# A change to a kernel

A Trainium2 kernel in raw Bass. Each change is traced through the code before it is run; then its result is given, and at the end why.

## The kernel

This version passes the check below. Parts that the changes do not touch are left out, as marked.

~~~python
from contextlib import ExitStack
import numpy as np
import concourse.bass as bass
from concourse import mybir
F32 = mybir.dt.float32
F32R = mybir.dt.float32r
I32 = mybir.dt.int32
ALU = mybir.AluOpType
ACT = mybir.ActivationFunctionType
AX_X = mybir.AxisListType.X
P = 128
C = 64
IMGS = 32
T = 1024
PAIRS = IMGS // 2
G = 2
GROUPS = PAIRS // G
CH = 512
NCH = T // CH
TB = T // P
IC = 16
E = 8
# ... lines 23 to 25 left out
CH_UNITS = 2 * EP * 2
US = G * CH_UNITS
VW = P + 2
LN_EPS = 1e-5
ATT_EPS = 1e-6
LNS = 4
# ... lines 32 to 41 left out
B_IM, B_OUT, G1, B1, G2, B2, B1E, B2E = 0, 1, 2, 3, 4, 5, 8, 16
NREP = 6
NSEL = 2 * EP
NORMS = 2 * TB
FAR = 1e30
# ... lines 47 to 62 stand in the diff
    with ExitStack() as ctx:
        def sb(name, shape, dt=F32):
            return ctx.enter_context(nc.sbuf_tensor(name, shape, dt))
        def sem(name):
            return ctx.enter_context(nc.semaphore(name))
        def sems(name):
            return [sem(f"{name}{g}") for g in range(G)]
        W = sb("W", [P, NW])
        X = sb("X", [P, G, T])
        XB = sb("XB", [P, 2, G, T])
        XN = sb("XN", [P, G, T])
# ... lines 74 to 81 stand in the diff
        RZ = sb("RZ", [P, G, TB, HEADS])
        SM = sb("SM", [P, 4, G, NORMS])
        H = sb("H", [P, 2, 2, CH])
        ACC = sb("ACC", [P, G, 2, T])
        TM = sb("TM", [P, 2, CH])
        CW = sb("CW", [P, 2, CH])
        WMC = sb("WMC", [P, P])
        W2C = sb("W2C", [P, C])
        W1G = sb("W1G", [P, HID])
# ... lines 91 to 94 left out
        REP = sb("REP", [P, NREP + NSEL, P], F32R)
        ST = sb("ST", [P, G, 32])
        def psum(name, columns):
            return ctx.enter_context(nc.psum_tensor(name, [P, columns], F32))
        R = [psum(f"R{s}", T) for s in range(G)]
        HP = [psum(f"HP{e}", CH) for e in range(2)]
        YC = [psum(f"YC{k}", CH) for k in range(2)]
        def w(name, rows=slice(0, P)):
            a, n = COLS[name]
            return W[rows, a:a + n]
        def col(k, rows=slice(0, P)):
# ... lines 106 to 108 left out
        def half(c):
            return slice(c * CH, (c + 1) * CH)
        def token_blocks(c):
            return slice(c * TB // NCH, (c + 1) * TB // NCH)
        def img(k):
            return slice(k * C, (k + 1) * C)
        Q = [BIG[:, s, 0, :] for s in range(G)]
        K = [BIG[:, s, 1, :] for s in range(G)]
        V = [BIG[:, s, 2:4, :].rearrange("p a t -> p (a t)")[:, 0:TB * VW].rearrange("p (j c) -> p j c", c=VW)
             for s in range(G)]
        U = [[BIG[:, s, k, :] for k in range(2)] for s in range(G)]
        HA = [[BIG[:, s, 2 + k, :] for k in range(2)] for s in range(G)]
# ... lines 121 to 133 left out
        im_act = sem("im_act")
        hl_high = sem("hl_high")
        hl_done = sem("hl_done")
        rep_ps = sem("rep_ps")
# ... lines 138 to 140 left out
        oc_act = sem("oc_act")
# ... lines 142 to 170 left out
        x2_done = sem("x2_done")
        xf_done = sem("xf_done")
        sp_high = sem("sp_high")
        sp_low = sem("sp_low")
        s_in = sems("s_in")
        gate_ps = sem("gate_ps")
        lg_done = sem("lg_done")
        lg_shifted = sem("lg_shifted")
        gate_exp = sem("gate_exp")
        cw_done = sem("cw_done")
        cwt_ps = sem("cwt_ps")
        cwt_done = sem("cwt_done")
# ... lines 183 to 186 left out
        cwb_done = sem("cwb_done")
        y_ps = sem("y_ps")
        comb_done = sem("comb_done")
        acc_done = sem("acc_done")
        fin_ps = sem("fin_ps")
        fin_done = sem("fin_done")
        out_done = sems("out_done")
# ... lines 194 to 199 stand in the diff
            if c is None:
                return (n - 1) * G + s + 1
            return ((n - 1) * G + s) * NCH + c + 1
        LAST = NCH - 1
        def unit(u):
            return u // CH_UNITS, u // (2 * EP) % 2, u // 2 % EP, u % 2
        ADDS = US // EP * (EP - 1)
# ... lines 207 to 232 stand in the diff
            sp.dma_start(W[:, :], wpack).then_inc(w_in, 16)
            sp.dma_start(BIG[:, 0, 0, :], w1e).then_inc(w_in, 16)
            sp.dma_start(BIG[:, 0, 1:3, :].rearrange("p a t -> p (a t)")[:, 0:(NREP + NSEL) * P],
# ... lines 236 to 242 stand in the diff
                        for k in range(2):
                            sp.dma_start(U[s][k][0:C, :], XN[img(k), s, :]).then_inc(u_in[s], 16)
                            sp.dma_start(U[s][k][C:P, :], T2[img(k), s, :]).then_inc(u_in[s], 16)
                def next_input():
                    if isinstance(a, int) and a == GROUPS - 1:
                        return
                    for s in range(G):
                        sp.wait_ge(xs_done, nth(a + 1, s))
                        sp.dma_start(X[:, s, :], xd[a * G + G + s]).then_inc(x_in[s], 16)
                def expert_input():
                    for s in range(G):
                        sp.wait_ge(sp_low, nth(a + 1, s, LAST))
                        for k in range(2):
                            sp.dma_start(S[0:C, par, s, k, :].bitcast(F32), XN[img(k), s, :])\
                                .then_inc(s_in[s], 16)
                            sp.dma_start(S[C:P, par, s, k, :].bitcast(F32), T2[img(k), s, :])\
                                .then_inc(s_in[s], 16)
                def gate_weights():
                    sp.wait_ge(cwt_done, a + 1)
                    for s in range(G):
                        for part in range(2):
                            sp.dma_start(CT[16 * part:16 * part + 16, par, s, :].bitcast(F32),
                                         CHL[:, s, part, :]).then_inc(ct_in[s], 16)
# ... lines 266 to 277 stand in the diff
        def _(pe):
            mm = nc.tensor.matmul
            pe.wait_ge(w_in, 48)
            mm(R[0][:, 0:P], w("wm_t"), w("center"), start=True, stop=True)
# ... lines 282 to 291 stand in the diff
                        pe.wait_ge(gn_done, nth(a + 1, s))
                        mm(R[s][0:C, half(c)], w("wim"), XN[:, s, half(c)], start=True, stop=True).then_inc(im_ps, 1)
                def replicate(n):
# ... lines 295 to 305 stand in the diff
                        for h in range(2):
                            for k in range(2):
                                last = mm(R[s][img(k), half(c)], w("ow")[:, C * h:C * h + C],
                                          BIG[:, s, 2 * k + h, half(c)], start=(h == 0), stop=(h == 1))
                        last.then_inc(oc_ps, 1)
                def blocks(c):
                    return range(c * TB // NCH, (c + 1) * TB // NCH)
                def tokens(s, c, src):
                    for j in blocks(c):
                        last = nc.tensor.transpose(R[s][:, P * j:P * j + P], src[:, s, P * j:P * j + P], w("ident"))
                    return last
# ... lines 317 to 322 stand in the diff
                        pe.wait_ge(ln_tok, nth(a * LNS + k, s, c))
                        tokens(s, c, T1).then_inc(ln_back, 1)
                def query():
                    for s, c in PIECES:
                        pe.wait_ge(xb_part, nth(a + 1, s, c))
                        mm(R[s][:, half(c)], w("wq"), XN[:, s, half(c)], start=True, stop=True).then_inc(qk_ps, 1)
                def by_token(s, c, src, weights):
                    for j in blocks(c):
                        last = mm(R[s][:, P * j:P * j + P], src[:, s, P * j:P * j + P], weights,
                                  start=True, stop=True)
                    return last
                def key():
# ... lines 335 to 337 left out
                def value():
# ... lines 339 to 341 left out
                def key_value():
                    for s in range(G):
                        pe.wait_ge(v_done, nth(a + 1, s, LAST))
                        pe.wait_ge(ones_set, nth(a + 1, s))
                        for j in range(TB):
                            last = mm(R[s][:, 0:VW], K[s][:, P * j:P * j + P], V[s][:, j, :],
                                      start=(j == 0), stop=(j == TB - 1))
                        last.then_inc(kv_ps, 1)
                def denominator():
                    for s in range(G):
                        pe.wait_ge(kv_done, nth(a + 1, s))
                        for j in range(TB):
                            last = mm(R[s][:, HEADS * j:HEADS * j + HEADS], Q[s][:, P * j:P * j + P], KS[:, s, :],
                                      start=True, stop=True)
                        last.then_inc(den_ps, 1)
                def numerator():
                    for s, c in PIECES:
                        if c == 0:
                            pe.wait_ge(den_eps, nth(a + 1, s))
                        for j in blocks(c):
                            last = mm(R[s][:, P * j:P * j + P], Q[s][:, P * j:P * j + P], KVM[:, s, :],
                                      start=True, stop=True)
                        last.then_inc(num_ps, 1)
                def attended():
# ... lines 366 to 368 left out
                def message():
                    for s, c in PIECES:
                        pe.wait_ge(att_done, nth(a + 1, s, c))
                        by_token(s, c, T1, WMC[:, :]).then_inc(ln_ps, 1)
# ... lines 373 to 380 left out
                def hidden_out():
                    for s, c in PIECES:
                        pe.wait_ge(h_done, nth(a * 2 + 2, s, c))
                        for k in range(2):
                            last = mm(R[s][img(k), half(c)], W2C[:, :], HA[s][k][:, half(c)],
                                      start=True, stop=True)
                        last.then_inc(y2_ps, 1)
                def tokens_3():
                    for s, c in PIECES:
                        pe.wait_ge(y2_done, nth(a + 1, s, c))
                        tokens(s, c, T1).then_inc(ln_ps, 1)
# ... lines 392 to 397 stand in the diff
                        pe.wait_ge(xf_done, nth(a + 1, s, c))
                        for j in blocks(c):
                            last = mm(R[s][:, 2 * E * j:2 * E * (j + 1)], T1[:, s, P * j:P * j + P], w("gw"),
                                      start=True, stop=True)
                        if c == LAST:
# ... lines 403 to 410 stand in the diff
                    if u % CH_UNITS == 0:
                        pe.wait_ge(s_in[s], g * 64 + 64)
                    for e in range(2):
                        ex = 2 * ep + e
                        mm(HP[e][:, :], WEH[:, ex, :], S[:, p, s, k, half(c)], start=True, stop=False)
                        mm(HP[e][:, :], WEL[:, ex, :], S[:, p, s, k, half(c)], start=False, stop=True)\
                            .then_inc(l1_ps, 1)
                def gate_weights(u):
                    s, k, ep, c = unit(u)
                    if u % CH_UNITS == 0:
                        pe.wait_ge(ct_in[s], b * 32 + 32)
                    if u >= 2 or not (isinstance(b, int) and b == 0):
                        pe.wait_ge(comb_done, b * US + u - 1)
                    mm(YC[u % 2][:, :], REP[:, NREP + k * EP + ep, :], CT[:, 1 - par, s, half(c)],
                       start=True, stop=True).then_inc(cwb_ps, 1)
                def expert(u):
                    s, k, ep, c = unit(u)
                    if u == 0:
                        gate_weights(0)
                    pe.wait_ge(gelu_done, (b * US + u + 1) * 2)
                    if u + 1 < US:
                        hidden_layers(b, 1 - par, u + 1)
                        gate_weights(u + 1)
                    pe.wait_ge(cwb_done, b * US + u + 1)
                    for e in range(2):
                        ex = 2 * ep + e
                        last = mm(YC[u % 2][img(e), :], w("w2e")[:, C * ex:C * ex + C], H[:, u % 2, e, :],
                                  start=True, stop=True)
                    last.then_inc(y_ps, 1)
# ... lines 440 to 454 stand in the diff
                    "low_1": lambda: replicate(4), "high_1": lambda: replicate(5),
                    "conv_out": conv_out, "centre_1": centre_1,
                    "features_1": lambda: features(1),
                    "query": query, "key": key, "value": value, "key_value": key_value,
                    "denominator": denominator, "numerator": numerator, "attended": attended,
                    "message": message, "features_2": lambda: features(2),
                    "hidden_0": lambda: hidden(0), "hidden_1": lambda: hidden(1),
                    "hidden_out": hidden_out, "tokens_3": tokens_3,
                    "features_3": lambda: features(3), "centre_4": centre_4,
# ... lines 464 to 471 stand in the diff
            act.wait_ge(w_in, 48)
# ... lines 473 to 480 stand in the diff
                        f(T1[0:32, s, half(c)], R[s][0:32, half(c)], ACT.Relu, bias=col(B_IM, slice(0, 32)))
                        f(T1[32:64, s, half(c)], R[s][32:64, half(c)], ACT.Tanh, bias=BT[32:64, :], scale=0.5)\
                            .then_inc(im_act, 1)
                def info(k):
                    for s, c in PIECES:
                        act.wait_ge(rep_ps, nth(a * NREP + 3 * k + 1, s, c))
                        f(T2[:, s, half(c)], R[s][:, half(c)], ACT.Copy).then_inc(ir_done, 1)
                def conv_out():
                    for s, c in PIECES:
                        act.wait_ge(oc_ps, nth(a + 1, s, c))
                        f(T1[:, s, half(c)], R[s][:, half(c)], ACT.Relu, bias=col(B_OUT), scale=0.5).then_inc(oc_act, 1)
                def square(k):
                    for s, c in PIECES:
                        act.wait_ge(ln_ps, nth(a * LNS + k, s, c))
                        f(T2[:, s, half(c)], R[s][:, half(c)], ACT.Square).then_inc(ln_sq, 1)
                def features_1():
# ... lines 497 to 504 stand in the diff
                    for s, c in PIECES:
                        act.wait_ge(xf_done, nth(a + 1, s, c))
                        f(XR[:, s, half(c)], T1[:, s, half(c)], ACT.Copy).then_inc(sp_high, 1)
                def copy_out(ready, n, dst, done):
# ... lines 509 to 511 left out
                def exponential(n):
                    for s, c in PIECES:
                        act.wait_ge(qk_ps, nth(a * 2 + n, s, c))
                        f(T1[:, s, half(c)], R[s][:, half(c)], ACT.Exp).then_inc(qk_exp, 1)
                def value():
# ... lines 517 to 524 left out
                def exponential_of_gates():
                    act.wait_ge(lg_shifted, a + 1)
                    f(gt(1), gt(0), ACT.Exp).then_inc(gate_exp, 1)
                def gelu(g, u):
                    ep = unit(u)[2]
                    for e in range(2):
                        act.wait_ge(l1_ps, (g * US + u) * 2 + e + 1)
                        f(H[:, u % 2, e, :], HP[e][:, :], ACT.Gelu, bias=col(B1E + 2 * ep + e))\
                            .then_inc(gelu_done, 1)
                def gate_weights(u):
                    if u >= 2 or not (isinstance(b, int) and b == 0):
                        act.wait_ge(comb_done, b * US + u - 1)
                    act.wait_ge(cwb_ps, b * US + u + 1)
                    f(CW[:, u % 2, :], YC[u % 2][:, :], ACT.Copy).then_inc(cwb_done, 1)
                def expert(u):
                    if u == 0:
                        gate_weights(0)
# ... lines 542 to 548 stand in the diff
                    "attended": lambda: copy_out(att_ps, a + 1, T1, att_done),
                    "message": lambda: square(2),
                    "features_2": lambda: copy_out(ln_back, a * LNS + 2, T2, msg_norm),
                    "hidden_0": lambda: hidden(0), "hidden_1": lambda: hidden(1),
                    "hidden_out": lambda: copy_out(y2_ps, a + 1, T1, y2_done),
# ... lines 554 to 565 stand in the diff
                        nc.gpsimd.tensor_tensor(XB[:, par, s, :], XB[:, par, s, :], X[:, s, :], ALU.add)\
                            .then_inc(xs_done, 1)
                def expert(u):
                    s, k, ep, c = unit(u)
                    if ep:
# ... lines 571 to 578 stand in the diff
            dve.wait_ge(w_in, 48)
            raw = BIG[:, 0, 0, :].rearrange("p (e h) -> p e h", h=HID)
            v.tensor_copy(WEH[:, :, :], raw).then_inc(dve_prep, 1)
            v.tensor_copy(REP[:, :, :], BIG[:, 0, 1:3, :].rearrange("p a t -> p (a t)")
# ... lines 583 to 585 left out
            v.tensor_scalar(W1G[:, :], w("w1"), col(G1), None, ALU.mult).then_inc(dve_prep, 1)
            dve.wait_ge(prep_pe, 1)
            v.tensor_copy(WMC[:, :], R[0][:, 0:P]).then_inc(dve_prep, 1)
            v.tensor_copy(W2C[:, :], R[0][:, CH:CH + C]).then_inc(dve_prep, 1)
            v.tensor_copy(BH[:, :], R[1][:, 0:1]).then_inc(dve_prep, 1)
# ... lines 591 to 603 stand in the diff
                    for _ in range(3):
                        link(v.tensor_tensor(t, y, y, ALU.mult))
                        link(v.tensor_tensor(t, t, hz, ALU.mult))
                        link(v.scalar_tensor_tensor(out=y, in0=t, scalar=-1.5, in1=y, op0=ALU.add, op1=ALU.mult))
                def channel_stats():
                    for s in range(G):
                        dve.wait_ge(x_in[s], a * 16 + 16)
                        for c in range(NCH):
                            ins = v.bn_stats(ST[:, s, 6 * c:6 * c + 6], X[:, s, half(c)])
                        ins.then_inc(gn_part, 1)
# ... lines 614 to 617 left out
                def group_stats():
# ... lines 619 to 623 left out
                    for s in range(G):
                        dve.wait_ge(gn_dev, nth(a + 1, s))
                        v.scalar_tensor_tensor(out=SM[:, 0, s, 0:1], in0=ST[:, s, 14:15], scalar=ST[:, s, 14:15],
                                               in1=R[s][:, 1:2], op0=ALU.mult, op1=ALU.add).then_inc(gn_var, 1)
                    dve.wait_ge(gn_var, nth(a + 1, G - 1))
                    link(v.tensor_scalar(SM[:, 1, :, 0:1], SM[:, 0, :, 0:1], LN_EPS, 0.5, ALU.add, ALU.mult))
# ... lines 630 to 644 stand in the diff
                        if h == 0:
                            dve.wait_ge(ir_done, nth(a * 2 + k + 1, s, c))
                        dve.wait_ge(rep_ps, nth(a * NREP + 3 * k + h + 2, s, c))
                        v.scalar_tensor_tensor(out=BIG[:, s, 2 * k + h, half(c)], in0=R[s][:, half(c)], scalar=1.0,
                                               in1=T2[:, s, half(c)], op0=ALU.add, op1=ALU.mult)\
                            .then_inc(prod_done, 1)
                def conv_out():
                    for s, c in PIECES:
                        dve.wait_ge(oc_act, nth(a + 1, s, c))
# ... lines 654 to 657 left out
                def norms(t):
                    return t.rearrange("p (n c) -> p n c", c=C)
                def some_norms(c):
                    return slice(c * NORMS // NCH, (c + 1) * NORMS // NCH)
                def squares(k):
                    for s, c in PIECES:
                        dve.wait_ge(ln_sq, nth(a * LNS + k, s, c))
                        v.reduce_sum(SM[:, 0, s, some_norms(c)], norms(T2[:, s, half(c)]), AX_X).then_inc(ln_stat, 1)
                def rstd(k):
                    dve.wait_ge(ln_stat, nth(a * LNS + k, G - 1, LAST))
# ... lines 668 to 674 stand in the diff
                                        SM[:, 3, s, some_norms(c)].unsqueeze(2)
                                        .broadcast_to([P, NORMS // NCH, C]), ALU.mult).then_inc(ln_tok, 1)
                def elu_plus_one(n, dst):
                    for s, c in PIECES:
                        dve.wait_ge(qk_exp, nth(a * 2 + n, s, c))
                        v.tensor_scalar(T1[:, s, half(c)], T1[:, s, half(c)], 1.0, None, ALU.min).then_inc(qk_min, 1)
                    for s, c in PIECES:
                        dve.wait_ge(qk_min, nth(a * 2 + n, s, c))
                        v.scalar_tensor_tensor(out=dst[s][:, half(c)], in0=R[s][:, half(c)], scalar=0.0, in1=T1[:, s, half(c)],
                                               op0=ALU.max, op1=ALU.add).then_inc(qk_done, 1)
                def key_value():
# ... lines 686 to 691 left out
                def denominator():
                    for s in range(G):
                        dve.wait_ge(den_ps, nth(a + 1, s))
                        v.tensor_scalar(RZ[:, s, :, :], R[s][:, 0:TB * HEADS].rearrange("p (j h) -> p j h", h=HEADS),
                                        ATT_EPS, None, ALU.add).then_inc(den_eps, 1)
                    for s in range(G):
                        dve.wait_ge(den_eps, nth(a + 1, s))
                        v.reciprocal(RZ[:, s, :, :], RZ[:, s, :, :]).then_inc(den_done, 1)
                def numerator():
                    for s, c in PIECES:
# ... lines 702 to 704 left out
                        v.tensor_tensor(T2[:, s, half(c)].rearrange("p (h d) -> p h d", d=HD),
                                        R[s][:, half(c)].rearrange("p (h d) -> p h d", d=HD),
                                        RZ[:, s, token_blocks(c), :].rearrange("p j h -> p (j h)").unsqueeze(2)
                                        .broadcast_to([P, TB * HEADS // NCH, HD]), ALU.mult).then_inc(msg_done, 1)
                def features_3():
                    for s, c in PIECES:
                        if c == 0:
                            dve.wait_ge(xs_done, nth(a + 1, s))
                        dve.wait_ge(ln_back, nth(a * LNS + 3, s, c))
                        v.scalar_tensor_tensor(out=XB[:, par, s, half(c)], in0=R[s][:, half(c)], scalar=col(G2),
                                               in1=XB[:, par, s, half(c)], op0=ALU.mult, op1=ALU.add)\
                            .then_inc(x2_done, 1)
                def features_4():
                    for s, c in PIECES:
# ... lines 719 to 765 stand in the diff
                    ins.then_inc(ct_high, 1)
                    dve.wait_ge(ct_high, a + 1)
                    for s in range(G):
                        ins = v.tensor_tensor(CHL[:, s, 1, :], R[s][:, 0:P], CHL[:, s, 0, :], ALU.subtract)
# ... lines 770 to 776 stand in the diff
                    dst = TM[:, u % 2, :] if ep else ACC[:, s, k, half(c)]
                    v.scalar_tensor_tensor(out=dst, in0=YC[u % 2][:, :], scalar=col(B2E + ep), in1=CW[:, u % 2, :],
# ... lines 779 to 805 stand in the diff
    f = lambda n: np.asarray(inputs[n])
    wp = np.zeros((P, NW), np.float32)
    def put(name, a, rows=0, at=0):
        a = np.atleast_2d(a)
        c = COLS[name][0] + at
        wp[rows:rows + a.shape[0], c:c + a.shape[1]] = a
    info, mask, ow = f("L0_conv_info_w"), f("L0_conv_mask_w"), f("L0_conv_out_w")
    wm, w1, w2 = f("L1_attn_Wm"), f("L1_attn_W1"), f("L1_attn_W2")
    centre = np.eye(C, dtype=np.float32) - np.float32(1 / C)
# ... lines 815 to 841 left out
    put("gb", np.broadcast_to(np.tile(f("L1_ffn_gate_b"), 2 * TB), (P, 2 * TB * E)))
# ... lines 843 to 867 left out
~~~

## The check

Each version is built for the chip and then run in the instruction-level simulator with its race detector on. The run must end, and the outputs must be finite and agree with the reference within bounds. A version can fail by a data race, a semaphore race, a deadlock, NaN or inf, wrong values, a read of memory that it has not written, or a refusal by the build. The simulator fills memory that was never written with NaN and refuses most reads of bytes that still belong to an earlier tile. The race detector takes semaphore waits and drains, with what follows from them, as order. Queue order serves between TensorE's matmuls and transposes, except in the row-tile case below; on another engine it does not order a compute instruction's write after an earlier compute instruction's read, whatever the distance. It also counts as data races, when nothing orders them, two engines on one PSUM bank and 32-partition quadrant, reads included; two matmuls from different row tiles of one tiling mode into one bank and quadrant; and two Pool instructions in which different Q7 cores both read or both write the same 16 partitions, the cores being counted from each operand's start partition. A wait on an engine's compute instruction covers its earlier compute instructions. Most reads of SBUF or PSUM bytes last written under another tensor's name are refused, padding included.

## Change 1, to the kernel above

~~~diff
--- before.py
+++ after.py
@@ -47,16 +47,22 @@
 HEADS = P // HD
 RSQRT_GUESS = float(0x5F3759DF - 0x400000 - 0x80000000)
 SCHEDULE = [
-    ("channel_stats", 1), ("group_stats", 1), ("group_norm", 0), ("info_mask", 1), ("info_0", 1),
-    ("low_0", 1), ("high_0", 1), ("info_1", 1), ("low_1", 1), ("high_1", 0), ("conv_out", 1),
-    ("centre_1", 1), ("rstd_1", 1), ("norm_1", 1), ("features_1", 1), ("query", 1), ("key", 1),
-    ("value", 0), ("key_value", 0), ("denominator", 1), ("numerator", 0), ("attended", 0),
-    ("message", 1), ("rstd_2", 1), ("norm_2", 0), ("features_2", 1), ("hidden_0", 0), ("hidden_1", 0),
-    ("hidden_out", 0), ("tokens_3", 1), ("rstd_3", 1), ("norm_3", 1), ("features_3", 1), ("centre_4", 1),
-    ("rstd_4", 1), ("norm_4", 1), ("features_4", 1), ("gates", 1), ("gate_exp", 1), ("finish_0", 0),
-    ("choose_1", 1), ("choose_2", 1), ("gate_rows", 1), ("first_unit", 0), ("finish_1", 0),
+    ("channel_stats", 1), ("gates", 1), ("group_stats", 0), ("gate_exp", 1), ("group_norm", 0),
+    ("choose_1", 1), ("info_mask", 1), ("choose_2", 1), ("gate_rows", 0),
+    ("info_0", 1), ("low_0", 1), ("first_unit", 0), ("high_0", 1), ("info_1", 1), ("low_1", 1), ("high_1", 0),
+    ("conv_out", 1), ("finish_1", 0),
+    ("centre_1", 1), ("rstd_1", 1), ("norm_1_0", 0), ("norm_1_1", 1), ("features_1", 1), ("query", 1),
+    ("key", 1), ("value", 0), ("key_value", 0), ("denominator", 1), ("numerator", 0), ("attended", 0),
+    ("message", 1), ("rstd_2", 1), ("norm_2_0", 0), ("norm_2_1", 1), ("features_2", 1), ("hidden_0", 0),
+    ("hidden_1", 0), ("hidden_out", 1), ("tokens_3", 1), ("rstd_3", 1), ("norm_3_0", 0), ("norm_3_1", 1),
+    ("features_3", 1), ("finish_0", 0), ("centre_4", 1), ("rstd_4", 1), ("norm_4_0", 0), ("norm_4_1", 1),
+    ("features_4", 1),
 ]
+CHAIN_STEPS = (1 + LNS) * 11
+ROUTER_STEPS = 14
+ROUTER = ("gates", "gate_exp", "choose_1", "choose_2", "gate_rows", "first_unit")
 assert sum(n for _, n in SCHEDULE) == US
+TAIL = sum(n for _, n in SCHEDULE[:[name for name, _ in SCHEDULE].index("first_unit")])
 def build(nc, x, wpack, w1e, reps, out):
     xd = x.rearrange("(n two) c t -> n (two c) t", two=2)
     od = out.rearrange("(n two) c t -> n (two c) t", two=2)
@@ -74,8 +80,10 @@
         T1 = sb("T1", [P, G, T])
         T2 = sb("T2", [P, G, T])
         BIG = sb("BIG", [P, G, 4, T])
+        IM = sb("IM", [P, G, T], F32R)
         S = sb("S", [P, 2, G, 2, T], F32R)
         CT = sb("CT", [P, 2, G, T], F32R)
+        RT = sb("RT", [P, G, 5 * P + NORMS])
         CHL = sb("CHL", [P, G, 2, P])
         KVM = sb("KVM", [P, G, P])
         KS = sb("KS", [P, G, HEADS])
@@ -194,6 +202,7 @@
         ones_set = sem("ones_set")
         dve_prep = sem("dve_prep")
         chain = sem("chain")
+        router = sem("router")
         ct_high = sem("ct_high")
         PIECES = [(s, c) for s in range(G) for c in range(NCH)]
         def nth(n, s, c=None):
@@ -207,26 +216,46 @@
         def adds(u):
             return u // (2 * EP) * 2 * (EP - 1) + max(u % (2 * EP) - 2, 0)
         def gt(k):
-            return T1[:, :, P * k:P * k + P]
+            return RT[:, :, P * k:P * k + P]
         def rows(t):
             return t.rearrange("p g (r e) -> p g r e", e=E)
-        def groups(eng, run, apart=0):
-            run(0, None, 0)
-            run(1, 0, 1)
+        def turn(a, b, c, par, parts):
+            stages, started, left = {}, None, None
+            if c is not None:
+                ends, left = parts(None, c, 1 - par)
+                stages["finish_1"] = ends.get("finish_1")
+            if b is not None:
+                ends, started = parts(None, b, par)
+                stages["finish_0"] = ends.get("finish_0")
+                router, _ = parts(b, None, 1 - par)
+                stages.update((name, router.get(name)) for name in ROUTER)
+            if a is not None:
+                dense, _ = parts(a, None, par)
+                stages.update((name, f) for name, f in dense.items()
+                              if name not in ROUTER and not name.startswith("finish"))
+            u = US - TAIL
+            for name, units in SCHEDULE:
+                if stages.get(name):
+                    stages[name]()
+                if name == "first_unit":
+                    u, left = 0, started
+                for _ in range(units if left else 0):
+                    left(u)
+                    u += 1
+                if not left:
+                    u += units
+        def turns(eng, parts, apart=0):
+            turn(0, None, None, 0, parts)
+            turn(1, 0, None, 1, parts)
             with eng.Fori(0, GROUPS // 2 - 1 - apart) as i:
-                run(i * 2 + 2, i * 2 + 1, 0)
-                run(i * 2 + 3, i * 2 + 2, 1)
+                turn(i * 2 + 2, i * 2 + 1, i * 2, 0, parts)
+                turn(i * 2 + 3, i * 2 + 2, i * 2 + 1, 1, parts)
             for a in range(GROUPS - 2 * apart, GROUPS):
-                run(a, a - 1, a % 2)
-            run(None, GROUPS - 1, 0)
-        def interleave(a, b, stages, expert):
-            u = 0
-            for name, units in SCHEDULE:
-                if name in stages and (b if name.startswith("finish") else a) is not None:
-                    stages[name]()
-                for _ in range(units if b is not None else 0):
-                    expert(u)
-                    u += 1
+                turn(a, a - 1, a - 2, a % 2, parts)
+            turn(None, GROUPS - 1, GROUPS - 2, 0, parts)
+            turn(None, None, GROUPS - 1, 1, parts)
+        def exists(g):
+            return not isinstance(g, int) or 0 <= g < GROUPS
         block = ctx.enter_context(nc.Block())
         @block.sync
         def _(sp):
@@ -236,7 +265,7 @@
                          reps).then_inc(w_in, 16)
             for s in range(G):
                 sp.dma_start(X[:, s, :], xd[s]).then_inc(x_in[s], 16)
-            def run(a, b, par):
+            def parts(a, b, par):
                 def message_norm():
                     for s in range(G):
                         sp.wait_ge(msg_norm, nth(a + 1, s, LAST))
@@ -266,12 +295,10 @@
                 def store(s):
                     sp.wait_ge(fin_done, (b * G + s + 1) * NCH)
                     sp.dma_start(od[b * G + s], XB[:, 1 - par, s, :]).then_inc(out_done[s], 16)
-                def expert(u):
-                    pass
-                interleave(a, b, {"features_1": next_input, "features_2": message_norm,
+                return {"features_1": next_input, "features_2": message_norm,
                                   "features_4": expert_input, "gate_rows": gate_weights, "finish_0": lambda: store(0),
-                                  "finish_1": lambda: store(1)}, expert)
-            groups(sp, run, apart=1)
+                                  "finish_1": lambda: store(1)}, lambda u: None
+            turns(sp, parts, apart=1)
             for s in range(G):
                 sp.wait_ge(out_done[s], GROUPS * 16)
         @block.tensor
@@ -282,10 +309,12 @@
             mm(R[0][:, CH:CH + C], w("w2_t"), w("center")[:, 0:C], start=True, stop=True)
             mm(R[1][:, 0:1], w("w1"), col(B1), start=True, stop=True).then_inc(prep_pe, 1)
             pe.wait_ge(prep_done, 1)
-            def run(a, b, par):
+            def parts(a, b, par):
                 def group_stats():
                     for s in range(G):
                         pe.wait_ge(gn_stat, nth(a + 1, s))
+                        if exists(a - 1):
+                            pe.wait_ge(lg_done, nth(a, s))
                         mm(R[s][:, 0:2], w("pairavg"), ST[:, s, 12:14], start=True, stop=True).then_inc(gn_avg, 1)
                 def info_mask():
                     for s, c in PIECES:
@@ -295,11 +324,13 @@
                     for s, c in PIECES:
                         if n == 0:
                             pe.wait_ge(hl_done, nth(a + 1, s, c))
+                            if exists(a - 1):
+                                pe.wait_ge(cwt_done, a)
                         elif n % 3 == 1:
                             pe.wait_ge(ir_done, nth(a * 2 + n // 3 + 1, s, c))
                         else:
                             pe.wait_ge(prod_done, nth(a * 4 + (n + 1) // 3 + n // 3, s, c))
-                        mm(R[s][:, half(c)], REP[:, n, :], S[:, par, s, 0, half(c)], start=True, stop=True).then_inc(rep_ps, 1)
+                        mm(R[s][:, half(c)], REP[:, n, :], IM[:, s, half(c)], start=True, stop=True).then_inc(rep_ps, 1)
                 def conv_out():
                     for s, c in PIECES:
                         pe.wait_ge(prod_done, nth(a * 4 + 4, s, c))
@@ -317,6 +348,8 @@
                 def centre_1():
                     for s, c in PIECES:
                         pe.wait_ge(x1_done, nth(a + 1, s, c))
+                        if exists(a - 2):
+                            pe.wait_ge(fin_done, nth(a - 1, 1, LAST))
                         by_token(s, c, X, w("center")).then_inc(ln_ps, 1)
                 def features(k):
                     for s, c in PIECES:
@@ -392,6 +425,8 @@
                 def centre_4():
                     for s, c in PIECES:
                         pe.wait_ge(x2_done, nth(a + 1, s, c))
+                        if exists(a - 1):
+                            pe.wait_ge(fin_done, nth(a, 0, LAST))
                         by_token(s, c, XB[:, par, :, :], w("center")).then_inc(ln_ps, 1)
                 def gates():
                     for s, c in PIECES:
@@ -403,8 +438,10 @@
                             last.then_inc(gate_ps, 1)
                 def gate_rows():
                     pe.wait_ge(cw_done, a + 1)
-                    for s in range(G):
-                        last = nc.tensor.transpose(R[s][:, 0:P], T1[:, s, 0:P], w("ident"))
+                    if exists(a + 1):
+                        pe.wait_ge(im_act, nth(a + 2, G - 1, LAST))
+                    for s in range(G):
+                        last = nc.tensor.transpose(R[s][:, 0:P], RT[:, s, 0:P], w("ident"))
                     last.then_inc(cwt_ps, 1)
                 def hidden_layers(g, p, u):
                     s, k, ep, c = unit(u)
@@ -440,15 +477,13 @@
                 def finish(s):
                     pe.wait_ge(comb_done, b * US + (s + 1) * CH_UNITS)
                     pe.wait_ge(acc_done, b * ADDS + adds((s + 1) * CH_UNITS))
-                    if a is not None and s == 0:
-                        pe.wait_ge(xf_done, nth(a + 1, G - 1, LAST))
+                    if exists(b + 1 + s):
+                        pe.wait_ge(oc_act if s else x2_done, nth(b + 2 + s, 0, LAST))
                     for c in range(NCH):
-                        if s:
-                            pe.wait_ge(fin_done, b * G * NCH + c + 1)
                         for k in range(2):
-                            last = mm(R[c][img(k), CH:T], w("fold"), ACC[:, s, k, half(c)], start=True, stop=True)
+                            last = mm(R[0][img(k), half(c)], w("fold"), ACC[:, s, k, half(c)], start=True, stop=True)
                         last.then_inc(fin_ps, 1)
-                interleave(a, b, {
+                return {
                     "group_stats": group_stats, "info_mask": info_mask,
                     "info_0": lambda: replicate(0), "low_0": lambda: replicate(1),
                     "high_0": lambda: replicate(2), "info_1": lambda: replicate(3),
@@ -464,8 +499,8 @@
                     "features_4": lambda: features(4), "gates": gates, "gate_rows": gate_rows,
                     "first_unit": lambda: hidden_layers(a, par, 0),
                     "finish_0": lambda: finish(0), "finish_1": lambda: finish(1),
-                }, expert)
-            groups(pe, run)
+                }, expert
+            turns(pe, parts)
         @block.scalar
         def _(act):
             f = nc.scalar.activation
@@ -473,8 +508,7 @@
             f(BT[:, :], col(B_IM), ACT.Copy, scale=0.5).then_inc(prep_split, 1)
             act.wait_ge(prep_done, 1)
             act.wait_ge(prep_split, 1)
-            def run(a, b, par):
-                first = b is None or (isinstance(b, int) and b == 0)
+            def parts(a, b, par):
                 def info_mask():
                     for s, c in PIECES:
                         act.wait_ge(im_ps, nth(a + 1, s, c))
@@ -497,8 +531,8 @@
                     for s, c in PIECES:
                         act.wait_ge(ln_back, nth(a * LNS + 1, s, c))
                         f(XN[:, s, half(c)], R[s][:, half(c)], ACT.Copy)
-                        if c == 0 and not first:
-                            act.wait_ge(out_done[s], b * 16)
+                        if c == 0 and exists(a - 2):
+                            act.wait_ge(out_done[s], a * 16 - 16)
                         f(XB[:, par, s, half(c)], R[s][:, half(c)], ACT.Identity, bias=col(B2)).then_inc(xb_part, 1)
                 def features_4():
                     copy_out(ln_back, a * LNS + 4, T1, xf_done)
@@ -542,7 +576,7 @@
                     if u + 1 < US:
                         gelu(b, u + 1)
                         gate_weights(u + 1)
-                interleave(a, b, {
+                return {
                     "info_mask": info_mask, "info_0": lambda: info(0), "info_1": lambda: info(1),
                     "conv_out": conv_out, "centre_1": lambda: square(1), "features_1": features_1,
                     "query": lambda: exponential(1), "key": lambda: exponential(2), "value": value,
@@ -554,12 +588,12 @@
                     "tokens_3": lambda: square(3), "centre_4": lambda: square(4),
                     "features_4": features_4,
                     "gate_exp": exponential_of_gates, "first_unit": lambda: gelu(a, 0),
-                }, expert)
-            groups(act, run)
+                }, expert
+            turns(act, parts)
         @block.gpsimd
         def _(pool):
             nc.gpsimd.memset(CT[:, :, :, :].bitcast(F32), 0.0).then_inc(ct_zero, 1)
-            def run(a, b, par):
+            def parts(a, b, par):
                 def residual():
                     for s in range(G):
                         pool.wait_ge(xb_part, nth(a + 1, s, LAST))
@@ -571,8 +605,8 @@
                         pool.wait_ge(comb_done, b * US + u + 1)
                         acc = ACC[:, s, k, half(c)]
                         nc.gpsimd.tensor_tensor(acc, TM[:, u % 2, :], acc, ALU.add).then_inc(acc_done, 1)
-                interleave(a, b, {"features_1": residual}, expert)
-            groups(pool, run)
+                return {"features_1": residual}, expert
+            turns(pool, parts)
         @block.vector
         def _(dve):
             v = nc.vector
@@ -591,13 +625,14 @@
             dve.wait_ge(dve_prep, 7)
             dve.wait_ge(ct_zero, 1)
             v.memset(ST[:, 0, 30:31], 0.0).then_inc(prep_done, 1)
-            chain_steps = [0]
-            def run(a, b, par):
-                steps = [0]
-                def link(ins):
-                    steps[0] += 1
-                    ins.then_inc(chain, 1)
-                    dve.wait_ge(chain, a * chain_steps[0] + steps[0])
+            def parts(a, b, par):
+                steps = {chain: 0, router: 0}
+                def link(ins, signal=chain, per_group=CHAIN_STEPS):
+                    steps[signal] += 1
+                    ins.then_inc(signal, 1)
+                    dve.wait_ge(signal, a * per_group + steps[signal])
+                def rlink(ins):
+                    link(ins, router, ROUTER_STEPS)
                 def rsqrt(n):
                     hz, t, y = (SM[:, k, :, 0:n] for k in (1, 2, 3))
                     link(v.tensor_scalar(y.bitcast(I32), hz.bitcast(I32), -0.5, RSQRT_GUESS, ALU.mult, ALU.add))
@@ -630,15 +665,17 @@
                     rsqrt(1)
                 def group_norm():
                     for s in range(G):
+                        if exists(a - 1):
+                            dve.wait_ge(s_in[s], a * 64)
                         v.tensor_scalar(XN[:, s, :], X[:, s, :], R[s][:, 0:1], SM[:, 3, s, 0:1],
                                         ALU.subtract, ALU.mult).then_inc(gn_done, 1)
                 def info_mask():
                     for s, c in PIECES:
                         dve.wait_ge(im_act, nth(a + 1, s, c))
-                        high = S[0:C, par, s, 0, half(c)]
+                        high = IM[0:C, s, half(c)]
                         v.tensor_copy(high, T1[0:C, s, half(c)]).then_inc(hl_high, 1)
                         dve.wait_ge(hl_high, nth(a + 1, s, c))
-                        v.tensor_tensor(S[C:P, par, s, 0, half(c)], T1[0:C, s, half(c)], high.bitcast(F32),
+                        v.tensor_tensor(IM[C:P, s, half(c)], T1[0:C, s, half(c)], high.bitcast(F32),
                                         ALU.subtract).then_inc(hl_done, 1)
                 def product(k, h):
                     for s, c in PIECES:
@@ -668,7 +705,6 @@
                     link(v.tensor_scalar(SM[:, 1, :, :], SM[:, 0, :, :], 0.5 / C, 0.5 * LN_EPS,
                                          ALU.mult, ALU.add))
                     rsqrt(NORMS)
-                    scale(0)
                 def scale(s):
                     for c in range(NCH):
                         v.tensor_tensor(norms(T1[:, s, half(c)]), norms(R[s][:, half(c)]),
@@ -719,47 +755,46 @@
                         dve.wait_ge(sp_high, nth(a + 1, s, c))
                         v.tensor_tensor(T2[:, s, half(c)], T1[:, s, half(c)], XN[:, s, half(c)], ALU.subtract)\
                             .then_inc(sp_low, 1)
-                best = T1[:, :, 6 * P:6 * P + 2 * TB]
+                best = RT[:, :, 5 * P:5 * P + NORMS]
                 def per_token(t):
                     return t.unsqueeze(3).broadcast_to([P, G, 2 * TB, E])
                 def first_largest(values, chosen):
-                    link(v.scalar_tensor_tensor(out=chosen, in0=values, scalar=0.0, op0=ALU.is_equal, op1=ALU.mult,
+                    rlink(v.scalar_tensor_tensor(out=chosen, in0=values, scalar=0.0, op0=ALU.is_equal, op1=ALU.mult,
                                                 in1=w("rank").unsqueeze(1).broadcast_to([P, G, P])))
-                    link(v.reduce_max(best, rows(chosen), AX_X))
-                    link(v.tensor_tensor(rows(chosen), rows(chosen), per_token(best), ALU.is_equal))
+                    rlink(v.reduce_max(best, rows(chosen), AX_X))
+                    rlink(v.tensor_tensor(rows(chosen), rows(chosen), per_token(best), ALU.is_equal))
                 def below_largest(t):
-                    link(v.reduce_max(best, rows(t), AX_X))
+                    rlink(v.reduce_max(best, rows(t), AX_X))
                     return v.tensor_tensor(rows(t), rows(t), per_token(best), ALU.subtract)
                 def gates():
-                    dve.wait_ge(sp_low, nth(a + 1, G - 1, LAST))
                     for s in range(G):
                         dve.wait_ge(gate_ps, nth(a + 1, s))
-                        v.tensor_tensor(T1[:, s, 0:P], R[s][:, 0:P], w("gb"), ALU.add).then_inc(lg_done, 1)
+                        v.tensor_tensor(RT[:, s, 0:P], R[s][:, 0:P], w("gb"), ALU.add).then_inc(lg_done, 1)
                     dve.wait_ge(lg_done, nth(a + 1, G - 1))
                     below_largest(gt(0)).then_inc(lg_shifted, 1)
                 def choose_1():
                     dve.wait_ge(lg_shifted, a + 1)
                     first_largest(gt(0), gt(2))
-                    link(v.scalar_tensor_tensor(out=gt(3), in0=gt(2), scalar=-FAR, in1=gt(0),
+                    rlink(v.scalar_tensor_tensor(out=gt(3), in0=gt(2), scalar=-FAR, in1=gt(0),
                                                 op0=ALU.mult, op1=ALU.add))
                 def choose_2():
-                    link(below_largest(gt(3)))
+                    rlink(below_largest(gt(3)))
                     first_largest(gt(3), gt(4))
-                    link(v.tensor_tensor(gt(2), gt(2), gt(4), ALU.add))
+                    rlink(v.tensor_tensor(gt(2), gt(2), gt(4), ALU.add))
                     dve.wait_ge(gate_exp, a + 1)
-                    link(v.tensor_tensor(gt(2), gt(2), gt(1), ALU.mult))
-                    link(v.reduce_sum(best, rows(gt(1)), AX_X))
-                    link(v.reciprocal(best, best))
+                    rlink(v.tensor_tensor(gt(2), gt(2), gt(1), ALU.mult))
+                    rlink(v.reduce_sum(best, rows(gt(1)), AX_X))
+                    rlink(v.reciprocal(best, best))
                     for s in range(G):
                         for k in range(2):
                             ins = v.tensor_tensor(
-                                T1[:, s, k * C:k * C + C].rearrange("p (e j) -> p j e", e=E),
-                                T1[:, s, 2 * P:3 * P].rearrange("p (j k e) -> p j k e", k=2, e=E)[:, :, k, :],
+                                RT[:, s, k * C:k * C + C].rearrange("p (e j) -> p j e", e=E),
+                                RT[:, s, 2 * P:3 * P].rearrange("p (j k e) -> p j k e", k=2, e=E)[:, :, k, :],
                                 best[:, s, :].rearrange("p (j k) -> p j k", k=2)[:, :, k].unsqueeze(2)
                                 .broadcast_to([P, TB, E]), ALU.mult)
                     ins.then_inc(cw_done, 1)
                 def gate_rows():
-                    chain_steps[0] = steps[0]
+                    assert steps[router] == ROUTER_STEPS
                     dve.wait_ge(cwt_ps, a + 1)
                     for s in range(G):
                         ins = v.tensor_copy(CHL[:, s, 0, :].bitcast(F32R), R[s][:, 0:P])
@@ -770,7 +805,7 @@
                     ins.then_inc(cwt_done, 1)
                 def expert(u):
                     s, k, ep, c = unit(u)
-                    if ep and adds(u - 1):
+                    if ep and (adds(u - 1) or exists(b - 1)):
                         dve.wait_ge(acc_done, b * ADDS + adds(u - 1))
                     dve.wait_ge(y_ps, b * US + u + 1)
                     dve.wait_ge(cwb_done, b * US + u + 1)
@@ -779,27 +814,27 @@
                                            op0=ALU.add, op1=ALU.mult).then_inc(comb_done, 1)
                 def finish(s):
                     for c in range(NCH):
-                        dve.wait_ge(fin_ps, (b * G + s) * NCH + c + 1)
+                        dve.wait_ge(fin_ps, nth(b + 1, s, c))
                         x = XB[:, 1 - par, s, half(c)]
-                        v.tensor_tensor(x, R[c][:, CH:T], x, ALU.add).then_inc(fin_done, 1)
-                interleave(a, b, {
+                        v.tensor_tensor(x, R[0][:, half(c)], x, ALU.add).then_inc(fin_done, 1)
+                return {
                     "channel_stats": channel_stats, "group_stats": group_stats, "group_norm": group_norm,
                     "info_mask": info_mask,
                     "low_0": lambda: product(0, 0), "high_0": lambda: product(0, 1),
                     "low_1": lambda: product(1, 0), "high_1": lambda: product(1, 1),
                     "conv_out": conv_out,
-                    "centre_1": lambda: squares(1), "rstd_1": lambda: rstd(1), "norm_1": lambda: scale(1),
+                    "centre_1": lambda: squares(1), "rstd_1": lambda: rstd(1), "norm_1_0": lambda: scale(0), "norm_1_1": lambda: scale(1),
                     "query": lambda: elu_plus_one(1, Q), "key": lambda: elu_plus_one(2, K),
                     "key_value": key_value, "denominator": denominator, "numerator": numerator,
-                    "message": lambda: squares(2), "rstd_2": lambda: rstd(2), "norm_2": lambda: scale(1),
-                    "tokens_3": lambda: squares(3), "rstd_3": lambda: rstd(3), "norm_3": lambda: scale(1),
+                    "message": lambda: squares(2), "rstd_2": lambda: rstd(2), "norm_2_0": lambda: scale(0), "norm_2_1": lambda: scale(1),
+                    "tokens_3": lambda: squares(3), "rstd_3": lambda: rstd(3), "norm_3_0": lambda: scale(0), "norm_3_1": lambda: scale(1),
                     "features_3": features_3,
-                    "centre_4": lambda: squares(4), "rstd_4": lambda: rstd(4), "norm_4": lambda: scale(1),
+                    "centre_4": lambda: squares(4), "rstd_4": lambda: rstd(4), "norm_4_0": lambda: scale(0), "norm_4_1": lambda: scale(1),
                     "features_4": features_4, "gates": gates,
                     "choose_1": choose_1, "choose_2": choose_2, "gate_rows": gate_rows,
                     "finish_0": lambda: finish(0), "finish_1": lambda: finish(1),
-                }, expert)
-            groups(dve, run)
+                }, expert
+            turns(dve, parts)
 def kernel(**inputs):
     import concourse.bacc as bacc
     from concourse.bass_utils import run_bass_kernel_spmd
~~~

### Trace

1. Hunks in order.
- SCHEDULE is reordered, and CHAIN_STEPS, ROUTER_STEPS, ROUTER and TAIL are new.
- IM and RT are new SBUF tensors, and semaphore `router` is new.
- `gt` moves from T1 to RT, and `turn`/`turns` replace `groups`/`interleave`.
- SP: `parts` returns its stages.
- PE: new waits on lg_done, cwt_done, fin_done and im_act, and in finish on oc_act or x2_done. Replicate reads IM, gate_rows reads RT, and finish uses R[0] only.
- ACT: the out_done wait is renumbered.
- Pool: wrapper only.
- DVE: links are split into chain and router, group_norm waits on s_in, info_mask writes IM, scale(0) becomes its own stage, and finish reads R[0].

2. Schedule sums. With EP = 4, CH_UNITS = 16 and US = 32. Units before first_unit are channel_stats, gates, gate_exp, choose_1, info_mask, choose_2, info_0 and low_0, so TAIL = 8. Running totals: 12 at conv_out, 17 at query, 19 at denominator, 23 at features_2, 27 at norm_3_1, 28 at features_3, 32 at the end. The assert holds.

3. Turns by hand, GROUPS = 8.
- Turn 0: dense only, `left` None.
- Turn 1: b=0. At first_unit u becomes 0, and units 0..23 run.
- Turn 2: c=0 runs u = 24..31, then b=1 runs 0..23.
- The loop covers a = 2..7. SP's loop covers 2..5, then 6 and 7.
- Turn 8 has b=7, c=6. Turn 9 has c=7 and par 1, so `parts(None, 7, 0)` gives 1-par = 1, the parity of 7.
- comb_done, acc_done and l1_ps counts therefore stay monotonic.

4. Link counts. Router: gates 1, choose_1 3+1, choose_2 1+1+3+1+1+1+1, total 14, equal to ROUTER_STEPS. The assert in gate_rows reads the same closure's `steps`. Chain: group_stats is 1 plus rsqrt's 1+9, so 11; each of four rstd calls is 11; 55 = CHAIN_STEPS. Left-out lines could hold a link; the printed ones agree.

5. Is XN overwritten while the expert-input DMAs still read it? group_norm now waits `s_in[s], a*64`. Each group adds four DMAs of 16 per s, so after group a-1 the count is a*64. At a=1 that is 64. T2 is rewritten by ACT info(0), which follows rep_ps, hl_done and that DVE wait. T1 is rewritten by ACT info_mask after im_ps, which PE issues after the gates matmuls and after gn_done; sp_low and sp_high precede s_in. All three are ordered.

6. PSUM R[s], bank 0, turn a. Gates wait xf_done before writing. group_stats waits `lg_done, nth(a, s)`, which is group a-1. info_mask waits gn_done. gate_rows for b waits `im_act, nth(a + 2, G - 1, LAST)`, which is group b+1, so ACT has read R. replicate(0) waits `cwt_done, a`, so DVE's CHL reads are over. No two engines meet on the bank.

7. finish_1 for c = a-2 writes R[0] after `oc_act` nth(c+3, 0, LAST), group a's conv_out. centre_1 then waits fin_done nth(a-1, 1, LAST), group a-2. finish_0 for b waits x2_done nth(b+2, 0, LAST), and centre_4 waits fin_done nth(a, 0, LAST). At a=1 the latter is 2, matching finish_0(0). DVE reads one half while PE writes the other: different banks. The finish order is (0,0), (0,1), (1,0), ..., matching the fin_done numbers.

8. What orders the last turns, where `exists` drops those waits? In turn 8, finish_1(6) must follow DVE's gate_rows reads of R[0]. Its wait is comb_done 6*32+32. DVE runs gate_rows after six tail units, so unit 31 follows it, and a wait on it covers the earlier reads. finish_0(7) waits comb_done 7*32+16, and DVE's finish_1(6) stands after unit 3. finish_1(7) waits for unit 31, after DVE's finish_0(7). The final drains of R[0] are covered.

9. ACC has a single buffer. Group b's unit 0 writes ACC[:, 0] in turn a; DVE waited fin_ps for finish_0(c) in turn a-1. Unit 16 writes ACC[:, 1]; it comes at total 24, after DVE's finish_1(c), which waits fin_ps. finish_0(b) stands at unit count 20, so comb_done of 16 and adds(16) = 12 are reachable. TM: the new `exists(b - 1)` makes u=2 wait for acc_done b*24, all of the previous group.

10. XB[:, par] is shared by a and c. ACT waits out_done[s] at a*16-16 = (a-1)*16, the stores through group a-2. SP issues store(1) at finish_1, ahead of features_1, so this wait can be met.

11. S, CT and CHL. S[:, par] is refilled after sp_low of group a, later than PE's unit 31 of a-2 in the same turn. CT of b's parity is refilled after cwt_done; its last readers, b-2's units, ran in turn b. CHL is rewritten after cwt_ps of the next group. PE had by then waited ct_in for u=0 (s=0) and u=16 (s=1), both within turn b+1, so the DMAs had read CHL.

12. RT writes. The five blocks end at 640 and `best` is 640..656, exactly 5*P+NORMS. Gates overwrites RT[0:P] after DVE waited cwt_ps of the previous group, which follows PE's transpose and cw_done. ACT's gt(1) follows lg_shifted. Overwriting gt(0) in choose_2 follows gate_exp. Each block is written before it is read.

13. IM. DVE writes both partition halves before PE's hl_done wait. The next turn's write waits im_act, which follows PE's later im_ps. The tensor_tensor inputs both start at partition 0, so the two-quadrant rule of the Trainium skill's VectorE page is not touched.

14. HP, H and YC across the c to b switch: PE's unit 31 waits gelu_done before hidden_layers(b, 0) overwrites HP. ACT's gelu(b, 0) follows l1_ps, issued after PE's earlier H reads. YC[0] waits comb_done b*32-1, unit 30 of c.

15. Deadlock: in the printed order every engine takes the same stage list. DVE's gate_rows needs PE's, which needs cw_done and im_act, both earlier. DVE's finish waits for PE's finish, whose waits are on earlier DVE, ACT and Pool work. SP's gate_rows, finish_1, features_1, features_2, finish_0, features_4 follow the same order. No cycle appears.

16. Space. The printed tensors come to 182720 bytes with RZ and KS guessed at 8 heads. REP and ST add 7424. W, WEH and WEL have left-out sizes, perhaps 18 KiB. The likely total is near 203 KiB, against about 208 KiB usable per the Trainium skill's SBUF page. The exact sum cannot be formed; it is tight but plausible.

17. Weighing: no printed line leaves an access open. The remaining doubts are the space total, a hidden link, and left-out readers of R in conv_out. The riskiest new access is finish writing R[0] amid group a's dense work, closed by `pe.wait_ge(oc_act if s else x2_done, nth(b + 2 + s, 0, LAST))` and by the fin_done waits in the centre stages. The forecast is a pass.

Verdict before the run: it passes the check (chance of passing: 80 in 100).

### Result

The version passed the check.

## Why change 1 passed

A near version failed with a data race:

~~~text
RaceCondition: Single-core race (core 0)
WRITE(TM) without proper synchronization with prior op READ(TM) which is Pool instruction #33, but this WRITE is only synchronized with Pool instructions through #32.
Prior Instruction I-6442 :  PL TensorTensor wait:S[comb_done]>=R[Pool_tmp_6439] out=[dt.float32@ACC_set+3072:[[4096, 128], [1, 512]]] in=[dt.float32@TM_set:[[1024, 128], [1, 512]], dt.float32@ACC_set+3072:[[4096, 128], [1, 512]]] op=AluOpType.add  update:S[acc_done]++1
[cut]
~~~

From that version to this one:

~~~diff
--- before.py
+++ after.py
@@ -806,5 +806,5 @@
                 def expert(u):
                     s, k, ep, c = unit(u)
-                    if ep and adds(u - 1):
+                    if ep and (adds(u - 1) or exists(b - 1)):
                         dve.wait_ge(acc_done, b * ADDS + adds(u - 1))
                     dve.wait_ge(y_ps, b * US + u + 1)
~~~

The easiest break is `TM`. DVE writes `TM[:, u % 2, :]`, and Pool reads it in its add into `ACC`. For units 2 and 3, `adds(u - 1)` is 0, so `if ep and adds(u - 1)` emits no wait. Here that matters at a group's start, because the previous group's last adds may still be reading.

The line `if ep and (adds(u - 1) or exists(b - 1))` makes both units wait for `acc_done` at `b * ADDS`, with `ADDS` 24, which is every earlier group's add.

The near version differs only in that condition. Its message names a Pool read into `ACC_set+3072` (s=1, k=1, c=0), which fits unit 30, the group's 23rd add. DVE's last `acc_done` wait, at unit 31, asks for adds(30) = 22, through unit 29: one Pool instruction short, as #32 against #33 says. The writer is not printed; it is likely unit 2 of the next group.

In the old kernel `finish_1` closed the schedule: PE waited `acc_done` for all 24 adds and DVE waited `fin_ps` before the next group. Now `finish_1` follows unit 3, so that chain comes too late.

The rule, from the check and the message, is that semaphore waits, with what follows from them, order two engines.

On a chip. No chip run of this version is shown, and a pass in the simulator leaves that open.

The trace in hindsight. The forecast was right. Step 9 decided it: "makes u=2 wait for acc_done b*24, all of the previous group" is the wait whose absence raced; unit 3 gets it too. The last step ranked finish on `R[0]` as riskiest, whereas the near run broke at `TM`. The pass settles the open space doubt of step 16, where head count and left-out sizes were guessed: the build found room. Step 4's doubt about hidden links is also settled as far as the simulated run goes. The doubt about left-out readers in conv_out showed no race in the simulator.

To carry over. When a software pipeline moves a stage that closed a group past the start of the next group, recheck every wait skipped for the first units because their count was 0, and find what now orders the shared double buffer across groups.
